# A change to a kernel

A Trainium2 kernel in raw Bass. Each change is traced through the code before it is run; then its result is given, and at the end why.

## The inputs

From the reference program:

~~~python
kernel_name = 'mk_gnn_resnorm_d2_gnn_r8_f81ab7'
~~~

The reference program's inputs, by name, type and shape:

~~~text
x: float32 [6250, 256]
src: int32 [106250]
dst: int32 [106250]
edge_weight: float32 [106250]
edge_weight_n2: float32 [106250]
L0_gnn_batch_ptr: int32 [65]
L0_gnn_W_rel: float32 [256, 256]
L0_gnn_b_rel: float32 [256]
L0_gnn_W_root: float32 [256, 256]
L0_gnn_ln1_w: float32 [256]
L0_gnn_ln1_b: float32 [256]
L0_gnn_W1: float32 [256, 256]
L0_gnn_b1: float32 [256]
L0_gnn_ln2_w: float32 [256]
L0_gnn_ln2_b: float32 [256]
L0_gnn_W2: float32 [256, 256]
L0_gnn_b2: float32 [256]
L1_gnn_gamma: float32 [256]
L1_gnn_beta: float32 [256]
L1_gnn_W_in: float32 [256, 256]
L1_gnn_b_in: float32 [256]
L1_gnn_W_out: float32 [256, 256]
L1_gnn_b_out: float32 [256]
L1_gnn_W_x2i: float32 [512, 512]
L1_gnn_b_x2i: float32 [512]
L1_gnn_W_h2h: float32 [256, 512]
~~~

## The kernel

This version passes the check below. Parts that the changes do not touch are left out, as marked.

~~~python
import concourse.bass as bass
from concourse import mybir
from contextlib import ExitStack
F32 = mybir.dt.float32
I32 = mybir.dt.int32
ALU = mybir.AluOpType
ACT = mybir.ActivationFunctionType
AX = mybir.AxisListType
ENG = mybir.EngineType
N = 6250
E = 106250
D = 256
P = 128
EPS = 1e-5
NB = -(-N // P)
NP = NB * P
LAST = N - (NB - 1) * P
UN = 8
NC = -(-E // (P * 2 * UN)) * 2 * UN
NS = -(-(NC + NB - 1) // (2 * UN)) * 2 * UN
IT = NS // (2 * UN)
TJ = -(-(NS + UN) // P)
TW = TJ * P
F = 3
AW = D + 2
KT = D // P
RING = 4
BW = 56
assert BW >= IT >= NB
def build(nc, a, out):
    ctx = ExitStack()
    with ctx:
        def sb(name, shape, dt=F32):
            return ctx.enter_context(nc.sbuf_tensor(name, shape, dt))
        sems = []
        def sem(name):
            s = ctx.enter_context(nc.semaphore(name))
            sems.append(s)
            return s
        y_dram = nc.dram_tensor("y_nodes", (NP, D), F32, kind="Internal").ap()
        list_dram = {k: nc.dram_tensor(f"{k}_list", (P * NS, F), I32, kind="Internal").ap() for k in ("dst", "src")}
        steps_dram = {k: nc.dram_tensor(f"{k}_steps", (2 * TJ, P), I32, kind="Internal").ap() for k in ("dst", "src")}
        acc_a = sb("acc_a", [P, NB * AW])
        acc_b = sb("acc_b", [P, NB * AW])
        rec = {"dst": sb("rec_dst", [P, NS, F], I32), "src": sb("rec_src", [P, NS, F], I32)}
# ... lines 46 to 48 left out
        oneh = sb("oneh", [P, RING, P])
        rec_s = sb("rec_s", [P, 2, UN, F], I32)
        rank_p = sb("rank_p", [P, NC])
        pos_i = sb("pos_i", [P, NC], I32)
        pos_s = sb("pos_s", [P, 2, UN], I32)
        sc_s = sb("sc_s", [P, 2, UN, F], I32)
        tab = {k: sb(f"tab_{k}", [1, 2 * TW], I32) for k in ("dst", "src")}
# ... lines 56 to 58 left out
        node_f = sb("node_f", [P, P])
        blk_i = sb("blk_i", [P, BW], I32)
        blk_f = sb("blk_f", [P, BW])
        blk_n = sb("blk_n", [P, BW])
# ... lines 63 to 68 left out
        off = {k: sb(f"off_{k}", [P, BW]) for k in ("dst", "src")}
# ... lines 70 to 74 left out
        flag_i = sb("flag_i", [P, 1], I32)
# ... lines 76 to 96 left out
        st6 = sb("st6", [P, 6, 6])
        mv = sb("mv", [P, 6, 2])
        rsd = sb("rsd", [P, 12])
# ... lines 100 to 110 left out
        raw = acc_a[:, 0:20 * D]
        wrel, wroot, w1T = (raw[:, k * 512:(k + 1) * 512].rearrange("p (t n) -> p t n", t=KT) for k in range(3))
        winT, woutT = (raw[:, (3 + k) * 512:(4 + k) * 512].rearrange("p (t n) -> p t n", t=KT) for k in range(2))
        wx = raw[:, 5 * 512:9 * 512].rearrange("p (t n) -> p t n", t=2 * KT)
        gd = gath[:, 0:16 * D].rearrange("p (s d) -> p s d", d=D)
        xs, xT, aggS, aggT, u1, rT, yo = (gd[:, 2 * k:2 * k + 2, :] for k in range(7))
        zs1, zs2 = gd[:, 14, :], gd[:, 15, :]
        yt, yT, s1T, s2T, hh = (gd[:, 2 * k:2 * k + 2, :] for k in range(5))
        gn = gd[:, 10:14, :]
        dd, oo = gd[:, 14, :], gd[:, 15, :]
        fo = msg[:, 0:2, 0:D]
        r3T = oneh[0:3, 0:2, :]
        sums = rec["dst"][:, :, :].rearrange("p c f -> p (c f)").bitcast(F32)[:, 0:4 * D].rearrange("p (s d) -> p s d", d=D)
        spread = [gd[:, q, :].rearrange("p (t n) -> p t n", t=KT) for q in range(2)]
        ps = [ctx.enter_context(nc.psum_tensor(f"ps{k}", [P, 512], F32)) for k in range(8)]
        s_in = sem("edges_loaded")
        s_wt = sem("weights_loaded")
        s_io = sem("iotas_made")
        s_cst = sem("constants_made")
        s_dve = sem("vector_chain")
        s_dead = sem("dead_lists_written")
        s_cnt = sem("counts_ready")
        s_tot = sem("totals_ready")
# ... lines 134 to 138 left out
        s_flag = sem("flag_ready")
        s_flt = sem("flag_summed")
        s_pos = {k: sem(f"{k}_positions_ready") for k in ("dst", "src")}
        s_stg = {k: sem(f"{k}_scatter_staged") for k in ("dst", "src")}
        s_sct = {k: [sem(f"{k}_scattered{h}") for h in range(2)] for k in ("dst", "src")}
        s_rel = {k: sem(f"{k}_list_loaded") for k in ("dst", "src")}
# ... lines 145 to 147 left out
        s_rec = sem("records_staged")
        s_gat = [sem(f"gathered{k}") for k in range(2 * UN)]
        s_msg = sem("message_scaled")
        s_oh = sem("one_hot_made")
        s_mm = sem("step_multiplied")
        s_add = sem("step_added")
        C_MSG, C_OH, C_MM, C_ADD = 2 * UN, UN, RING, RING
        s_apart = {ENG.Pool: sem("pool_waited"), ENG.DVE: sem("vector_waited")}
        s_gdt = sem("ring_and_sums_reset")
        s_sum = sem("sums_staged")
# ... lines 158 to 166 left out
        block = ctx.enter_context(nc.Block())
        def ge_(eng, s, val):
            if not isinstance(val, int) or val > 0:
                eng.wait_ge(s, val)
        def wait_apart(eng, s, val):
            eng.wait_ge(s, val)
            eng.sem_inc(s_apart[eng.engine], 1)
        def tiles(eng, body):
            body(0)
            with eng.Fori(1, (NB - 1) // 2) as i:
                body(i)
        def lists():
            return {"dst": (rec["dst"], 0), "src": (src_rec, 1)}
        def reload_list(sp, k):
            for h in range(2):
                sp.wait_ge(s_sct[k][h], 16 * NC // 2)
            sp.dma_start(rec[k][:, :, :].rearrange("p c f -> p (c f)"),
                         list_dram[k].rearrange("(p c) f -> p (c f)", p=P)).then_inc(s_rel[k], 16)
        def tile_loads(sp, t):
            sp.wait_ge(s_add, C_ADD + NS)
            sp.dma_start(xs[:, 0, :], a["x"][0:P, :]).then_inc(d["xs_loaded0"], 16)
            sp.dma_start(xT[:, 0, :].rearrange("p (t n) -> p t n", t=KT), a["xT"][:, :, 0:P]).then_inc(d["xs_loaded0"], 16)
        def tile_loads_r(sp, t, h):
            sp.wait_ge(d["o_stats"], t - 1)
            sp.dma_start(xs[:, h, :], a["x"][bass.ds(t * P, P), :]).then_inc(d[f"xs_loaded{h}"], 16)
            sp.dma_start(xT[:, h, :].rearrange("p (t n) -> p t n", t=KT),
                         a["xT"][:, :, bass.ds(t * P, P)]).then_inc(d[f"xs_loaded{h}"], 16)
        def y_store(sp, t, h):
            sp.wait_ge(d["y_ready"], t + 1)
            sp.dma_start(y_dram[bass.ds(t * P, P), :], yo[:, h, :]).then_inc(d[f"y_stored{h}"], 16)
        def yt_load(sp, t, h):
            sp.wait_ge(d["f_stats"], t + 1)
            sp.dma_start(yt[:, h, :], y_dram[bass.ds(t * P, P), :]).then_inc(d[f"yt_loaded{h}"], 16)
        def out_store(sp, t, h):
            sp.dma_start(out[bass.ds(t * P, P), :], fo[:, h, :]).then_inc(d[f"out_stored{h}"], 16)
        @block.sync
        def _(sp):
            for t, v in ((dst_i, a["dst_pc"]), (dnx_i, a["dnx_pc"]), (src_i, a["src_pc"]), (w_f, a["w_pc"]), (w2_f, a["w2_pc"])):
                sp.dma_start(t, v).then_inc(s_in, 16)
            sp.wait_ge(s_io, 2)
            for k in ("dst", "src"):
                sp.dma_start(list_dram[k].rearrange("(p c) f -> p (c f)", p=P),
                             rec["src"][:, :, :].rearrange("p c f -> p (c f)")).then_inc(s_dead, 16)
            for n, k in enumerate(("dst", "src")):
                sp.wait_ge(s_tbi, n + 1)
                sp.dma_start(steps_dram[k], stp_i[:, :]).then_inc(s_tbs, 16)
                sp.wait_ge(s_tbs, 16 * n + 16)
                sp.dma_start(tab[k][:, :], steps_dram[k].rearrange("a b -> (a b)")[None, :]).then_inc(s_tbl, 16)
            sp.wait_ge(s_flag, 1)
            uns = sp.value_load(flag_i[0:1, 0:1], min_val=0, max_val=1)
            with sp.If(uns > 0):
                reload_list(sp, "dst")
            tile_loads(sp, 0)
            def pair(i):
                for h in (1, 0):
                    t = 2 * i + (2 - h)
                    tile_loads_r(sp, t, h)
                    y_store(sp, 2 * i + (1 - h), 1 - h)
            tiles(sp, pair)
            y_store(sp, NB - 1, 0)
            reload_list(sp, "src")
            sp.wait_ge(d["y_stored0"], 16 * ((NB + 1) // 2))
            sp.wait_ge(d["y_stored1"], 16 * (NB // 2))
            sp.wait_ge(s_add, C_ADD + 3 * NS)
            yt_load(sp, 0, 0)
            def pair(i):
                for h in (1, 0):
                    yt_load(sp, 2 * i + (2 - h), h)
                    sp.wait_ge(d["f_out"], 2 * i + (2 - h))
                    out_store(sp, 2 * i + (1 - h), 1 - h)
            tiles(sp, pair)
            sp.wait_ge(d["f_out"], NB)
            sp.dma_start(out[(NB - 1) * P:N, :], fo[0:LAST, 0, :]).then_inc(d["out_stored0"], 16)
            sp.wait_ge(d["out_stored0"], 16 * ((NB + 1) // 2))
            sp.wait_ge(d["out_stored1"], 16 * (NB // 2))
        def scatter_pool(pool, k):
            pool.wait_ge(s_dead, 32)
            with pool.Fori(0, NC // (2 * UN)) as i:
                for h in range(2):
                    wait_apart(pool, s_stg[k], 4 * i + 2 * h + 2)
                    for j in range(UN):
                        nc.gpsimd.indirect_dma_start(
                            out=list_dram[k], out_offset=bass.IndirectOffsetOnAxis(ap=pos_s[:, h, j:j + 1], axis=0),
                            in_=sc_s[:, h, j, :], in_offset=None).then_inc(s_sct[k][h], 16)
        def gather_pool(pool, table, phase):
            with pool.Fori(0, IT) as i:
                for h in range(2):
                    pool.wait_ge(s_rec, phase * (NS + UN) + 2 * UN * i + UN * h + UN)
                    for j in range(UN):
                        wait_apart(pool, s_msg, phase * NS + 2 * UN * i + UN * h + j + 1)
                        nc.gpsimd.indirect_dma_start(
                            out=g_row[:, UN * h + j, 0:D], out_offset=None, in_=table,
                            in_offset=bass.IndirectOffsetOnAxis(ap=rec_s[:, h, j, 0:1], axis=0),
                        ).then_inc(s_gat[UN * h + j], 16)
        @block.gpsimd
        def _(pool):
            nc.gpsimd.iota(node_i[:, :], pattern=[[1, P]], base=0, channel_multiplier=0).then_inc(s_io, 1)
            nc.gpsimd.iota(blk_i[:, :], pattern=[[1, BW]], base=0, channel_multiplier=0)
            nc.gpsimd.iota(t_i[:, :], pattern=[[P, TJ]], base=0, channel_multiplier=1)
            nc.gpsimd.memset(rec["src"][:, :, 0], 0)
            nc.gpsimd.memset(rec["src"][:, :, 1].bitcast(F32), -1.0)
            nc.gpsimd.memset(rec["src"][:, :, 2], 0).then_inc(s_io, 1)
            nc.gpsimd.memset(rec["dst"][:, NC:NS, 0], 0)
            nc.gpsimd.memset(rec["dst"][:, NC:NS, 1].bitcast(F32), -1.0)
            nc.gpsimd.memset(rec["dst"][:, NC:NS, 2], 0)
            nc.gpsimd.memset(ones[:, :], 1.0).then_inc(s_io, 1)
            nc.gpsimd.memset(ident[:, :], 0.0).then_inc(s_io, 1)
            pool.wait_ge(s_io, 4)
            nc.gpsimd.affine_select(out=ident[:, :], in_=ident[:, :], compare_op=ALU.not_equal, fill=1.0, base=0,
                                    pattern=[[-1, P]], channel_multiplier=1)
# ... lines 277 to 283 left out
            nc.gpsimd.memset(epsc[:, :], EPS)
            nc.gpsimd.memset(mhalf[:, :], -0.5).then_inc(s_cst, 1)
            pool.wait_ge(s_flag, 1)
            uns = pool.value_load(flag_i[0:1, 0:1], min_val=0, max_val=1)
            with pool.If(uns > 0):
                scatter_pool(pool, "dst")
            gather_pool(pool, a["x"], 0)
            scatter_pool(pool, "src")
            pool.wait_ge(d["y_stored0"], 16 * ((NB + 1) // 2))
            pool.wait_ge(d["y_stored1"], 16 * (NB // 2))
            pool.wait_ge(s_gdt, 1)
            gather_pool(pool, y_dram, 1)
            gather_pool(pool, y_dram, 2)
            def h_tile(t, h):
                pool.wait_ge(d[f"yt_loaded{h}"], 8 * t + (8 if h else 16))
                pool.wait_ge(d["f_stats"], t + 1)
                nc.gpsimd.tensor_tensor(hh[:, h, :], yt[:, h, :], st_row[:, 0, :], ALU.mult).then_inc(s_hm, 1)
                pool.wait_ge(s_hm, t + 1)
                nc.gpsimd.tensor_tensor(hh[:, h, :], hh[:, h, :], st_row[:, 1, :], ALU.add).then_inc(d["h_ready"], 1)
            def rstd(t, h):
                pool.wait_ge(d["f_stats"], t + 3)
                nc.gpsimd.tensor_tensor(rsd[:, 4 + h:5 + h], mv[:, h, 1:2], epsc[:, :], ALU.add).then_inc(s_ve, 1)
                pool.wait_ge(s_ve, t + 1)
                nc.gpsimd.tensor_tensor(rsd[:, 6 + h:7 + h], rsd[:, 4 + h:5 + h], mhalf[:, :], ALU.pow).then_inc(d["f_rstd"], 1)
            def sums_tile(t, h):
                ge_(pool, d["f_transposed"], t - 1)
                for q, acc in enumerate((acc_a, acc_b)):
                    nc.gpsimd.tensor_copy(sums[:, 2 * h + q, :], acc[:, bass.ds(t * AW, D)])
                nc.gpsimd.tensor_copy(rs3s[:, h, :], rs3[:, bass.ds(t, 1), :].rearrange("p o c -> p (o c)")).then_inc(s_sum, 1)
            pool.wait_ge(d["bn_rows_copied"], 1)
            pool.wait_ge(d["rs3_ready"], 1)
            sums_tile(0, 0)
            h_tile(0, 0)
            def pair(i):
                for h in (1, 0):
                    sums_tile(2 * i + (2 - h), h)
                    h_tile(2 * i + (2 - h), h)
                    rstd(2 * i + (1 - h), 1 - h)
            tiles(pool, pair)
            rstd(NB - 1, 0)
        def scatter_act(act, k):
            src, _ = lists()[k]
            act.wait_ge(s_pos[k], 1)
            def body(i):
                for h in range(2):
                    c = 2 * UN * i + UN * h
                    ge_(act, s_sct[k][h], 16 * UN * i)
                    nc.scalar.copy(sc_s[:, h, :, :], src[:, bass.ds(c, UN), :]).then_inc(s_stg[k], 1)
                    nc.scalar.copy(pos_s[:, h, :], pos_i[:, bass.ds(c, UN)]).then_inc(s_stg[k], 1)
            body(0)
            with act.Fori(1, NC // (2 * UN)) as i:
                body(i)
        def scale_act(act, phase):
            with act.Fori(0, IT) as i:
                for s in range(2 * UN):
                    t = 2 * UN * i + s
                    act.wait_ge(s_gat[s], 16 * (IT * phase) + 16 * i + 16)
                    act.wait_ge(s_mm, phase * NS + t + 1)
                    nc.scalar.activation(msg[:, s % RING, 0:D + 1], g_row[:, s, :], ACT.Copy,
                                         scale=rec_s[:, s // UN, s % UN, 2:3].bitcast(F32)).then_inc(s_msg, 1)
        @block.scalar
        def _(act):
# ... lines 346 to 352 left out
                (wx, a["W_x2i"].rearrange("(t p) n -> p t n", p=P)),
                (wh[:, :, :], a["W_h2h"].rearrange("(t p) n -> p t n", p=P)),
                (brl[:, :], a["b_rel"]), (bio[:, 0, :], a["b_in"]), (bio[:, 1, :], a["b_out"]),
                (gb[:, 0, :], a["gamma"]), (gb[:, 1, :], a["beta"]), (bx[0:1, :], a["b_x2i"]),
                (b1row, a["b1"].broadcast_to((P, D)))]
            for k, n in enumerate(("ln1_w", "ln1_b", "ln2_w", "ln2_b", "b2")):
                raw_loads.append((rows[:, k, :], a[n].broadcast_to((P, D))))
            for t, v in raw_loads:
                act.dma_start(t, v).then_inc(s_wt, 16)
            act.wait_ge(s_flag, 1)
            uns = act.value_load(flag_i[0:1, 0:1], min_val=0, max_val=1)
            with act.If(uns > 0):
                scatter_act(act, "dst")
            scale_act(act, 0)
            def a_tile(t, h):
                act.wait_ge(d["rc_ready"], t + 1)
                act.wait_ge(d["agg_transposed"], t + 1)
                nc.scalar.activation(aggS[:, h, :], acc_a[:, bass.ds(t * AW, D)], ACT.Copy,
                                     scale=rsd[:, h:h + 1]).then_inc(d["agg_scaled"], 1)
                act.wait_ge(d["agg_transposed"], t + 3)
                act.wait_ge(d["z1_ready"], t + 1)
                nc.scalar.copy(aggT[:, h, :], ps[0][:, 0:D]).then_inc(d["aggT_copied"], 1)
                act.wait_ge(d["z1_stats"], t + 1)
                nc.scalar.activation(rsd[:, 2 + h:3 + h], mv[:, h, 1:2], ACT.Sqrt, bias=epsc[:, 0:1]).then_inc(d["z1_std"], 1)
            def b_tile(t, h):
                act.wait_ge(d["z1_norm"], t + 1)
                nc.scalar.activation(u1[:, h, :], u1[:, h, :], ACT.Relu).then_inc(d["r1_relu"], 1)
                act.wait_ge(d["r1_transposed"], t + 1)
                act.wait_ge(d["z2_ready"], t + 1)
                nc.scalar.copy(rT[:, h, :], ps[2][:, 0:D]).then_inc(d["rT_copied"], 1)
                act.wait_ge(d["z2_stats"], t + 1)
                nc.scalar.activation(rsd[:, 4 + h:5 + h], mv[:, 2 + h, 1:2], ACT.Sqrt, bias=epsc[:, 0:1]).then_inc(d["z2_std"], 1)
                act.wait_ge(d["o_stats"], t + 1)
                nc.scalar.activation(rsd[:, 6 + h:7 + h], mv[:, 4 + h, 1:2], ACT.Sqrt, bias=epsc[:, 0:1]).then_inc(d["o_std"], 1)
            a_tile(0, 0)
            def pair(i):
                for h in (1, 0):
                    a_tile(2 * i + (2 - h), h)
                    b_tile(2 * i + (1 - h), 1 - h)
            tiles(act, pair)
            b_tile(NB - 1, 0)
            act.wait_ge(d["bn_stats_ready"], 1)
            nc.scalar.activation(rsd[:, 8:8 + KT], fst[:, :, 1], ACT.Sqrt, bias=epsc[:, 0:1]).then_inc(d["bn_std"], 1)
            scatter_act(act, "src")
            act.wait_ge(s_gdt, 1)
            scale_act(act, 1)
            scale_act(act, 2)
            def c_tile(t, h):
                act.wait_ge(d["f_transposed"], t + 1)
                act.wait_ge(d["f_product"], t + 1)
                nc.scalar.copy(yT[:, h, :], ps[0][:, 0:D])
                nc.scalar.copy(s1T[:, h, :], ps[0][:, D:2 * D]).then_inc(d["f_copied_act"], 1)
            def g_tile(t, h):
                act.wait_ge(d["f_product"], t + 3)
                act.wait_ge(d["f_stats"], t + 1)
                nc.scalar.activation(gn[:, 2 * h, :], ps[2 + h][:, 0:D], ACT.Sigmoid)
                nc.scalar.activation(gn[:, 2 * h + 1, :], ps[2 + h][:, D:2 * D], ACT.Tanh).then_inc(d["gates_ready"], 1)
            c_tile(0, 0)
            def pair(i):
                for h in (1, 0):
                    c_tile(2 * i + (2 - h), h)
                    g_tile(2 * i + (1 - h), 1 - h)
            tiles(act, pair)
            g_tile(NB - 1, 0)
        def steps_pe(pe, phase):
            with pe.Fori(0, IT) as i:
                for s in range(2 * UN):
                    t = 2 * UN * i + s
                    pe.wait_ge(s_oh, C_OH + phase * NS + t + 1)
                    pe.wait_ge(s_msg, C_MSG + phase * NS + t + 1)
                    pe.wait_ge(s_add, phase * NS + t + 1)
                    nc.tensor.matmul(ps[s % RING][:, 0:AW], oneh[:, s % RING, :], msg[:, s % RING, :],
                                     start=True, stop=True).then_inc(s_mm, 1)
        @block.tensor
        def _(pe):
            pe.wait_ge(s_cst, 1)
            def totals(n):
                pe.wait_ge(s_cnt, n + 1)
                nc.tensor.matmul(ps[6][:, 0:BW], ones[:, :], cnt[:, :], start=True, stop=True)
                nc.tensor.matmul(ps[6][:, 64:64 + BW], ltri[:, :], cnt[:, :], start=True, stop=True).then_inc(s_tot, 1)
                if n == 0:
                    pe.wait_ge(s_flt, 1)
                    nc.tensor.matmul(ps[6][:, 128:129], ones[:, :], bad[:, :], start=True, stop=True).then_inc(s_tot, 1)
                pe.wait_ge(s_tr, n + 1)
                nc.tensor.transpose(ps[7][0:2 * TJ, 0:P], stp[:, 0:2 * TJ], ident[:, :]).then_inc(s_trd, 1)
            totals(0)
            pe.wait_ge(s_wt, 16 * 20)
            pe.wait_ge(s_fwc, 1)
            for lhs, k0 in ((wrel, 0), (wroot, 1)):
                for m in range(KT):
                    for k in range(KT):
                        last = nc.tensor.matmul(ps[k0][:, m * D:(m + 1) * D], lhs[:, k, m * P:(m + 1) * P], w1T[:, k, :],
                                                start=(k == 0), stop=(k == KT - 1))
                last.then_inc(s_fw, 1)
            for k in range(KT):
                last = nc.tensor.matmul(ps[2][:, 0:D], brb[:, k, :], w1T[:, k, :], start=(k == 0), stop=(k == KT - 1))
            last.then_inc(s_fw, 1)
            n = 1
            for q, lhs in enumerate((winT, woutT)):
                for m in range(KT):
# ... lines 453 to 455 left out
                    for k in range(KT):
                        last = nc.tensor.matmul(ps[bank][:, :], lhs[:, k, m * P:(m + 1) * P], wx[:, q * KT + k, :],
                                                start=(k == 0), stop=(k == KT - 1))
                    last.then_inc(s_fw, 1)
            for q in range(2):
                for k in range(KT):
                    nc.tensor.matmul(ps[5][0:3, :], sel3[:, q, k, :], wx[:, q * KT + k, :], start=(q == 0 and k == 0), stop=False)
            nc.tensor.matmul(ps[5][0:3, :], one3[0:1, :], bx[0:1, :], start=False, stop=True).then_inc(s_fw, 1)
            totals(1)
            pe.wait_ge(s_az, 1)
            steps_pe(pe, 0)
            def a_tile(t, h):
                pe.wait_ge(d["agg_scaled"], t + 1)
                pe.wait_ge(d["aggT_copied"], t + 1)
                for k in range(KT):
                    last = nc.tensor.transpose(ps[0][:, k * P:(k + 1) * P], aggS[:, h, k * P:(k + 1) * P], ident[:, :])
                last.then_inc(d["agg_transposed"], 1)
                pe.wait_ge(d[f"xs_loaded{h}"], 16 * t + (16 if h else 32))
                pe.wait_ge(d["aggT_copied"], t + 2)
                pe.wait_ge(d["z1_stats"], t)
                for k in range(KT):
                    nc.tensor.matmul(ps[1][:, 0:D], xT[:, h, k * P:(k + 1) * P], wQ[:, k, :], start=(k == 0), stop=False)
                for k in range(KT):
                    last = nc.tensor.matmul(ps[1][:, 0:D], aggT[:, h, k * P:(k + 1) * P], wP[:, k, :], start=False, stop=(k == KT - 1))
                last.then_inc(d["z1_ready"], 1)
            def b_tile(t, h):
                pe.wait_ge(d["r1_relu"], t + 1)
                pe.wait_ge(d["rT_copied"], t)
                for k in range(KT):
                    last = nc.tensor.transpose(ps[2][:, k * P:(k + 1) * P], u1[:, h, k * P:(k + 1) * P], ident[:, :])
                last.then_inc(d["r1_transposed"], 1)
                pe.wait_ge(d["rT_copied"], t + 1)
                pe.wait_ge(d["z2_stats"], t)
                for k in range(KT):
                    last = nc.tensor.matmul(ps[3][:, 0:D], rT[:, h, k * P:(k + 1) * P], w2T[:, k, :], start=(k == 0), stop=(k == KT - 1))
                last.then_inc(d["z2_ready"], 1)
                pe.wait_ge(d["y_ready"], t + 1)
                pe.wait_ge(d["y_statted"], t)
                for k in range(KT):
                    last = nc.tensor.transpose(ps[4][:, k * P:(k + 1) * P], yo[:, h, k * P:(k + 1) * P], ident[:, :])
                last.then_inc(d["y_transposed"], 1)
            a_tile(0, 0)
            def pair(i):
                for h in (1, 0):
                    a_tile(2 * i + (2 - h), h)
                    b_tile(2 * i + (1 - h), 1 - h)
# ... lines 502 to 517 left out
            def c_tile(t, h):
                pe.wait_ge(d[f"yt_loaded{h}"], 8 * t + (8 if h else 16))
                pe.wait_ge(d["f_copied_act"], t)
                pe.wait_ge(d["f_copied_dve"], t)
                for k in range(KT):
                    nc.tensor.transpose(ps[0][:, k * P:(k + 1) * P], yt[:, h, k * P:(k + 1) * P], ident[:, :])
                pe.wait_ge(s_sum, t + 1)
                for q in range(2):
                    for k in range(KT):
                        nc.tensor.transpose(ps[(q + 1) // 2][:, ((q + 1) % 2 * KT + k) * P:((q + 1) % 2 * KT + k + 1) * P],
                                            sums[:, 2 * h + q, k * P:(k + 1) * P], ident[:, :])
                nc.tensor.transpose(ps[1][0:3, 2 * D - P:2 * D], rs3s[:, h, :], ident[:, :]).then_inc(d["f_transposed"], 1)
# ... lines 530 to 540 left out
            def pair(i):
                for h in (1, 0):
                    c_tile(2 * i + (2 - h), h)
                    m_tile(2 * i + (1 - h), 1 - h)
# ... lines 545 to 547 left out
        def _(dve):
            v = nc.vector
            chain = [0, 0]
            def link(ins, apart=False):
                chain[0] += 1
                ins.then_inc(s_dve, 1)
                if apart:
                    wait_apart(dve, s_dve, chain[1] + chain[0])
                else:
                    dve.wait_ge(s_dve, chain[1] + chain[0])
            class looped:
                def __init__(self, n, per):
                    self.n, self.per = n, per
                def start(self, i):
                    self.at = chain[0]
                    chain[1] = i * self.per
                def end(self):
                    assert chain[0] - self.at == self.per, (chain[0] - self.at)
                    chain[0] = self.at + self.n * self.per
                    chain[1] = 0
# ... lines 568 to 584 left out
            def records(k, key_i, row_i, wt):
                r = lists()[k][0]
                link(v.tensor_copy(r[:, 0:NC, 0], row_i))
                link(v.tensor_copy(r[:, 0:NC, 1].bitcast(F32), key_i))
                link(v.tensor_copy(r[:, 0:NC, 2].bitcast(F32), wt))
                link(v.tensor_single_scalar(shr, key_i, 7, ALU.arith_shift_right))
                link(v.tensor_copy(blk[k], shr))
            def counts(k):
                lp = looped(NB, 1)
                with dve.Fori(0, NB) as b:
                    lp.start(b)
                    link(v.tensor_scalar(mask, blk[k], blk_f[:, bass.ds(b, 1)], None, ALU.is_equal, ALU.add,
                                         accum_out=cnt[:, bass.ds(b, 1)]))
                    lp.end()
            def shifted(o, x):
                link(v.tensor_copy(twi[:, :], x))
                link(v.tensor_single_scalar(twi[:, :], twi[:, :], 7, ALU.arith_shift_right))
                link(v.tensor_copy(o, twi[:, :]))
            def step_tables(k, n):
                T = lambda q: tw[:, q, :]
# ... lines 605 to 642 left out
                if n:
                    dve.wait_ge(s_tbs, 16 * n)
                v.tensor_copy(stp_i[:, :], ps[7][0:2 * TJ, 0:P]).then_inc(s_tbi, 1)
            def rank_block(k, b):
                link(v.tensor_scalar(mask, blk[k], blk_f[:, bass.ds(b, 1)], None, ALU.is_equal))
                link(v.tensor_tensor_scan(scan, mask, mask, off[k][:, bass.ds(b, 1)], ALU.add, ALU.max), True)
                link(v.copy_predicated(rank_p[:, :], mask.bitcast(I32), scan))
            def positions(k):
                link(v.tensor_scalar(scan, rank_p[:, :], 1.0, None, ALU.subtract))
                link(v.tensor_copy(shr, scan))
                mi = mask.bitcast(I32)
                link(v.tensor_single_scalar(mi, shr, P - 1, ALU.bitwise_and))
                link(v.tensor_single_scalar(shr, shr, 7, ALU.arith_shift_right))
                link(v.scalar_tensor_tensor(pos_i[:, :], mi, float(NS), shr, ALU.mult, ALU.add))
                dve.sem_inc(s_pos[k], 1)
# ... lines 658 to 664 left out
            link(v.tensor_scalar(flag[:, :], ps[6][:, 128:129], 1.0, None, ALU.min))
            v.tensor_copy(flag_i[:, :], flag[:, :]).then_inc(s_flag, 1)
            step_tables("dst", 0)
            records("src", src_i, dst_i, w2_f)
# ... lines 669 to 677 left out
            dve.wait_ge(s_fw, 3)
            v.tensor_tensor(cb[:, :], ps[2][:, 0:D], b1row, ALU.add).then_inc(s_fwc, 1)
            for n in range(4):
                dve.wait_ge(s_fw, 4 + n)
# ... lines 682 to 688 left out
            step_tables("src", 1)
            dve.wait_ge(s_flag, 1)
            uns = dve.value_load(flag_i[0:1, 0:1], min_val=0, max_val=1)
            keep = chain[0]
# ... lines 693 to 695 left out
                    lp.start(b)
                    rank_block("dst", b)
                    lp.end()
                positions("dst")
                dve.wait_ge(s_rel["dst"], 16)
                used = chain[0] - keep
            with dve.If(uns < 1):
                dve.sem_inc(s_dve, used)
            dve.wait_ge(s_dve, chain[0])
            def stage(k, phase, g, half):
                dve.wait_ge(s_msg, phase * NS + UN * g + UN)
                dve.wait_ge(s_oh, phase * NS + UN * g)
                vals = nc.values_load_multi_w_load_instructions(
                    tab[k][0:1, bass.ds(UN * g, UN)], engines=[ENG.DVE], min_val=0, max_val=NS - 1,
                    skip_runtime_bounds_check_because="the table is clamped to its list")[1]
                for j in range(UN):
                    v.tensor_copy(rec_s[:, half, j, :], rec[k][:, bass.ds(vals[j], 1), :].rearrange("p o f -> p (o f)")
                                  ).then_inc(s_rec, 1)
            def sum_steps(k, acc, phase, extra=None, per=0):
                dve.wait_ge(s_tbl, 32)
                stage0(k, phase)
                lp = looped(IT, per)
                with dve.Fori(0, IT) as i:
                    lp.start(i)
                    for h in range(2):
                        g = 2 * i + h
                        stage(k, phase, g + 1, 1 - h)
                        vals = nc.values_load_multi_w_load_instructions(
                            tab[k][0:1, bass.ds(TW + UN * g, UN)], engines=[ENG.DVE], min_val=0, max_val=NB - 1,
                            skip_runtime_bounds_check_because="the table counts the blocks' ends, of which there are NB - 1")[1]
                        def hot(j):
                            t = UN * g + j
                            r = (UN * h + j) % RING
                            dve.wait_ge(s_mm, phase * NS + t + 1)
                            if j == 0:
                                dve.wait_ge(s_rec, phase * (NS + UN) + UN * g + UN)
                            v.tensor_scalar(oneh[:, r, :], node_f[:, :], blk_n[:, bass.ds(vals[j], 1)],
                                            rec_s[:, h, j, 1:2].bitcast(F32), ALU.add, ALU.is_equal).then_inc(s_oh, 1)
                        def add(j):
                            t = UN * g + j
                            r = (UN * h + j) % RING
                            dve.wait_ge(s_add, phase * NS + t + RING)
                            dve.wait_ge(s_mm, phase * NS + t + RING + 1)
                            o = acc[:, bass.ds(vals[j] * AW, AW)]
                            v.tensor_tensor(o, o, ps[r][:, 0:AW], ALU.add).then_inc(s_add, 1)
                        LAG = 3
                        for j in range(UN):
                            hot(j)
                            if j >= LAG:
                                add(j - LAG)
                        for j in range(UN - LAG, UN):
                            add(j)
                    if extra is not None:
                        extra(i)
                    lp.end()
            def stage0(k, phase):
                if phase:
                    dve.wait_ge(s_rec, phase * (NS + UN))
                    dve.wait_ge(s_msg, phase * NS + 2 * UN)
                    dve.wait_ge(s_oh, phase * NS + UN)
                vals = nc.values_load_multi_w_load_instructions(
                    tab[k][0:1, 0:UN], engines=[ENG.DVE], min_val=0, max_val=NS - 1,
                    skip_runtime_bounds_check_because="the table is clamped to its list")[1]
                for j in range(UN):
                    v.tensor_copy(rec_s[:, 0, j, :], rec[k][:, bass.ds(vals[j], 1), :].rearrange("p o f -> p (o f)")
                                  ).then_inc(s_rec, 1)
            sum_steps("dst", acc_a, 0, extra=lambda i: rank_block("src", i), per=3)
            positions("src")
            def norm(o, z, q, w, b, rs):
                link(v.reciprocal(rsd[:, rs:rs + 1], rsd[:, rs:rs + 1]))
                link(v.scalar_tensor_tensor(z, z, mv[:, q, 0:1], w, ALU.subtract, ALU.mult))
                return v.scalar_tensor_tensor(o, z, rsd[:, rs:rs + 1], b, ALU.mult, ALU.add)
            def count_tile(t, h):
                ge_(dve, d["agg_scaled"], t)
                link(v.tensor_scalar(rsd[:, h:h + 1], acc_a[:, bass.ds(t * AW + D + 1, 1)], 1.0, None, ALU.max))
                v.reciprocal(rsd[:, h:h + 1], rsd[:, h:h + 1]).then_inc(d["rc_ready"], 1)
            def a_tile(t, h):
                count_tile(t, h)
                dve.wait_ge(d["z1_ready"], t + 3)
                link(v.tensor_tensor(zs1, ps[1][:, 0:D], cb[:, :], ALU.add))
                link(v.bn_stats(st6[:, h, :], zs1), True)
                v.bn_aggr(mv[:, h, :], st6[:, h, :]).then_inc(d["z1_stats"], 1)
                dve.wait_ge(d["z1_std"], t + 1)
                ge_(dve, d["r1_transposed"], t - 1)
                norm(u1[:, h, :], zs1, h, rows[:, 0, :], rows[:, 1, :], 2 + h).then_inc(d["z1_norm"], 1)
            def b_tile(t, h):
                dve.wait_ge(d["z2_ready"], t + 3)
                link(v.tensor_tensor(zs2, ps[3][:, 0:D], rows[:, 4, :], ALU.add))
                link(v.bn_stats(st6[:, 2 + h, :], zs2), True)
                v.bn_aggr(mv[:, 2 + h, :], st6[:, 2 + h, :]).then_inc(d["z2_stats"], 1)
                dve.wait_ge(d["z2_std"], t + 1)
                link(norm(zs2, zs2, 2 + h, rows[:, 2, :], rows[:, 3, :], 4 + h))
                link(v.scalar_tensor_tensor(zs2, zs2, 0.0, xs[:, h, :], ALU.max, ALU.add))
                link(v.bn_stats(st6[:, 4 + h, :], zs2), True)
                v.bn_aggr(mv[:, 4 + h, :], st6[:, 4 + h, :]).then_inc(d["o_stats"], 1)
                dve.wait_ge(d["o_std"], t + 1)
                link(v.reciprocal(rsd[:, 6 + h:7 + h], rsd[:, 6 + h:7 + h]))
                ge_(dve, d[f"y_stored{h}"], 8 * t - (8 if h else 0))
                v.tensor_scalar(yo[:, h, :], zs2, mv[:, 4 + h, 0:1], rsd[:, 6 + h:7 + h], ALU.subtract, ALU.mult).then_inc(d["y_ready"], 1)
            def y_stats(t, last):
                dve.wait_ge(d["y_transposed"], t + 1)
                m = LAST if last else P
                for k in range(KT):
                    ins = v.bn_stats(stats[:, k, bass.ds(t, 1), :].rearrange("p o c -> p (o c)"), ps[4][:, k * P:k * P + m])
                ins.then_inc(d["y_statted"], 1)
            PER = 2 * (1 + 2 + 2 + 2 + 3 + 1 + 1 + 1)
            def pair(i):
                for h in (1, 0):
                    a_tile(2 * i + (2 - h), h)
                    b_tile(2 * i + (1 - h), 1 - h)
                    y_stats(2 * i + (1 - h), False)
# ... lines 807 to 837 left out
            for h in range(2):
                dve.wait_ge(s_sct["src"][h], 16 * NC // 2)
            dve.wait_ge(s_stg["src"], 2 * NC // UN)
            v.memset(acc_b[:, :], 0.0)
            dve.wait_ge(d["y_stored0"], 16 * ((NB + 1) // 2))
# ... lines 843 to 845 left out
            sum_steps("dst", acc_a, 1)
            dve.wait_ge(s_rel["src"], 16)
            sum_steps("src", acc_b, 2)
            dve.wait_ge(s_add, C_ADD + 3 * NS)
            for q, acc in enumerate((acc_a, acc_b)):
                ins = v.tensor_copy(rs3[:, :, q:q + 1], acc[:, :].rearrange("p (b c) -> p b c", c=AW)[:, :, D:D + 1])
            ins.then_inc(d["rs3_ready"], 1)
            def c_tile(t, h):
                dve.wait_ge(d["f_transposed"], t + 1)
                dve.wait_ge(d["f_product"], t + 1)
                v.tensor_copy(s2T[:, h, :], ps[1][:, 0:D])
                v.tensor_copy(r3T[:, h, :], ps[1][0:3, 2 * D - P:2 * D]).then_inc(d["f_copied_dve"], 1)
            def o_tile(t, h):
                g_, n_ = gn[:, 2 * h, :], gn[:, 2 * h + 1, :]
                dve.wait_ge(d["gates_ready"], t + 3)
                dve.wait_ge(d["h_ready"], t + 1)
                link(v.tensor_tensor(dd, hh[:, h, :], n_, ALU.subtract))
                link(v.tensor_tensor(dd, dd, g_, ALU.mult))
                link(v.tensor_tensor(oo, n_, yt[:, h, :], ALU.add))
                link(v.tensor_tensor(oo, oo, dd, ALU.add))
                link(v.bn_stats(st6[:, h, :], oo), True)
                v.bn_aggr(mv[:, h, :], st6[:, h, :]).then_inc(d["f_stats"], 1)
                dve.wait_ge(d["f_rstd"], t + 1)
                ge_(dve, d[f"out_stored{h}"], 8 * t - (8 if h else 0))
                v.tensor_scalar(fo[:, h, :], oo, mv[:, h, 0:1], rsd[:, 6 + h:7 + h], ALU.subtract, ALU.mult).then_inc(d["f_out"], 1)
            c_tile(0, 0)
            def pair(i):
                for h in (1, 0):
                    c_tile(2 * i + (2 - h), h)
                    o_tile(2 * i + (1 - h), 1 - h)
            pair(0)
            lp = looped((NB - 1) // 2 - 1, 10)
            with dve.Fori(1, (NB - 1) // 2) as i:
                lp.start(i - 1)
                pair(i)
                lp.end()
            o_tile(NB - 1, 0)
def kernel(**inputs):
    import numpy as np
    import concourse.bacc as bacc
    from concourse.bass_utils import run_bass_kernel_spmd
    g = {k: np.asarray(v) for k, v in inputs.items()}
    def edges(v, fill, shift=0):
        full = np.full(NC * P + 1, fill, v.dtype)
        full[:E] = v
        return np.ascontiguousarray(full[shift:shift + NC * P].reshape(NC, P).T)
    x = np.zeros((NP, D), g["x"].dtype)
    x[:N] = g["x"]
    def column(v):
        return np.ascontiguousarray(v.reshape(-1, P).T)
    def row(v):
        return np.ascontiguousarray(v[None, :])
    arrays = {
        "x": x, "xT": np.ascontiguousarray(x.T.reshape(KT, P, NP).transpose(1, 0, 2)),
        "src_pc": edges(g["src"], NP - 1), "dst_pc": edges(g["dst"], NP - 1), "dnx_pc": edges(g["dst"], NP - 1, 1),
        "w_pc": edges(g["edge_weight"], 0), "w2_pc": edges(g["edge_weight_n2"], 0),
        "W_rel": g["L0_gnn_W_rel"], "W_root": g["L0_gnn_W_root"],
        "W1T": np.ascontiguousarray(g["L0_gnn_W1"].T), "W2T": np.ascontiguousarray(g["L0_gnn_W2"].T),
        "W_inT": np.ascontiguousarray(g["L1_gnn_W_in"].T), "W_outT": np.ascontiguousarray(g["L1_gnn_W_out"].T),
        "W_x2i": g["L1_gnn_W_x2i"], "W_h2h": g["L1_gnn_W_h2h"],
        "b_rel": column(g["L0_gnn_b_rel"]), "b_in": column(g["L1_gnn_b_in"]), "b_out": column(g["L1_gnn_b_out"]),
        "gamma": column(g["L1_gnn_gamma"]), "beta": column(g["L1_gnn_beta"]),
        "b_x2i": row(g["L1_gnn_b_x2i"]), "b1": row(g["L0_gnn_b1"]), "b2": row(g["L0_gnn_b2"]),
        "ln1_w": row(g["L0_gnn_ln1_w"]), "ln1_b": row(g["L0_gnn_ln1_b"]),
        "ln2_w": row(g["L0_gnn_ln2_w"]), "ln2_b": row(g["L0_gnn_ln2_b"]),
    }
    nc = bacc.Bacc("TRN2", target_bir_lowering=False, num_devices=1)
    ins = {k: nc.dram_tensor(k, v.shape, mybir.dt.from_np(v.dtype), kind="ExternalInput").ap() for k, v in arrays.items()}
    out = nc.dram_tensor("out", (N, D), F32, kind="ExternalOutput").ap()
    build(nc, ins, out)
    r = run_bass_kernel_spmd(nc, [arrays], core_ids=[0])
    return r.results[0]["out"]
~~~

## The check

Each version is built for the chip and then run in the instruction-level simulator with its race detector on. The run must end, and the outputs must be finite and agree with the reference within bounds. A version can fail by a data race, a semaphore race, a deadlock, NaN or inf, wrong values, a read of memory that it has not written, or a refusal by the build. The simulator fills memory that was never written with NaN and refuses most reads of bytes that still belong to an earlier tile.

## Change 1, to the kernel above

~~~diff
--- before.py
+++ after.py
@@ -19,11 +19,12 @@
 NC = -(-E // (P * 2 * UN)) * 2 * UN
 NS = -(-(NC + NB - 1) // (2 * UN)) * 2 * UN
 IT = NS // (2 * UN)
-TJ = -(-(NS + UN) // P)
+TJ = -(-(NS + 12) // P)
 TW = TJ * P
 F = 3
 AW = D + 2
 KT = D // P
+AHEAD = 12
 RING = 4
 BW = 56
 assert BW >= IT >= NB
@@ -117,10 +118,11 @@
         zs1, zs2 = gd[:, 14, :], gd[:, 15, :]
         yt, yT, s1T, s2T, hh = (gd[:, 2 * k:2 * k + 2, :] for k in range(5))
         gn = gd[:, 10:14, :]
-        dd, oo = gd[:, 14, :], gd[:, 15, :]
+        dd = gd[:, 14, :]
         fo = msg[:, 0:2, 0:D]
         r3T = oneh[0:3, 0:2, :]
         sums = rec["dst"][:, :, :].rearrange("p c f -> p (c f)").bitcast(F32)[:, 0:4 * D].rearrange("p (s d) -> p s d", d=D)
+        oo = rec["dst"][:, :, :].rearrange("p c f -> p (c f)").bitcast(F32)[:, 4 * D:6 * D].rearrange("p (s d) -> p s d", d=D)
         spread = [gd[:, q, :].rearrange("p (t n) -> p t n", t=KT) for q in range(2)]
         ps = [ctx.enter_context(nc.psum_tensor(f"ps{k}", [P, 512], F32)) for k in range(8)]
         s_in = sem("edges_loaded")
@@ -198,6 +200,7 @@
             sp.wait_ge(d["f_stats"], t + 1)
             sp.dma_start(yt[:, h, :], y_dram[bass.ds(t * P, P), :]).then_inc(d[f"yt_loaded{h}"], 16)
         def out_store(sp, t, h):
+            sp.wait_ge(d["f_out"], t + 1)
             sp.dma_start(out[bass.ds(t * P, P), :], fo[:, h, :]).then_inc(d[f"out_stored{h}"], 16)
         @block.sync
         def _(sp):
@@ -232,27 +235,37 @@
             def pair(i):
                 for h in (1, 0):
                     yt_load(sp, 2 * i + (2 - h), h)
-                    sp.wait_ge(d["f_out"], 2 * i + (2 - h))
-                    out_store(sp, 2 * i + (1 - h), 1 - h)
+                    if h == 0 or not isinstance(i, int):
+                        out_store(sp, 2 * i - h, h)
             tiles(sp, pair)
+            out_store(sp, NB - 2, 1)
             sp.wait_ge(d["f_out"], NB)
             sp.dma_start(out[(NB - 1) * P:N, :], fo[0:LAST, 0, :]).then_inc(d["out_stored0"], 16)
             sp.wait_ge(d["out_stored0"], 16 * ((NB + 1) // 2))
             sp.wait_ge(d["out_stored1"], 16 * (NB // 2))
         def scatter_pool(pool, k):
+            src = lists()[k][0]
             pool.wait_ge(s_dead, 32)
-            with pool.Fori(0, NC // (2 * UN)) as i:
+            pool.wait_ge(s_pos[k], 1)
+            def body(i):
                 for h in range(2):
+                    c = 2 * UN * i + UN * h
+                    ge_(pool, s_sct[k][h], 16 * UN * i)
+                    nc.gpsimd.tensor_copy(sc_s[:, h, :, :], src[:, bass.ds(c, UN), :]).then_inc(s_stg[k], 1)
+                    nc.gpsimd.tensor_copy(pos_s[:, h, :], pos_i[:, bass.ds(c, UN)]).then_inc(s_stg[k], 1)
                     wait_apart(pool, s_stg[k], 4 * i + 2 * h + 2)
                     for j in range(UN):
                         nc.gpsimd.indirect_dma_start(
                             out=list_dram[k], out_offset=bass.IndirectOffsetOnAxis(ap=pos_s[:, h, j:j + 1], axis=0),
                             in_=sc_s[:, h, j, :], in_offset=None).then_inc(s_sct[k][h], 16)
+            body(0)
+            with pool.Fori(1, NC // (2 * UN)) as i:
+                body(i)
         def gather_pool(pool, table, phase):
             with pool.Fori(0, IT) as i:
                 for h in range(2):
-                    pool.wait_ge(s_rec, phase * (NS + UN) + 2 * UN * i + UN * h + UN)
                     for j in range(UN):
+                        pool.wait_ge(s_rec, phase * (NS + AHEAD) + 2 * UN * i + UN * h + j + 1)
                         wait_apart(pool, s_msg, phase * NS + 2 * UN * i + UN * h + j + 1)
                         nc.gpsimd.indirect_dma_start(
                             out=g_row[:, UN * h + j, 0:D], out_offset=None, in_=table,
@@ -314,25 +327,18 @@
             pool.wait_ge(d["rs3_ready"], 1)
             sums_tile(0, 0)
             h_tile(0, 0)
+            sums_tile(1, 1)
             def pair(i):
                 for h in (1, 0):
-                    sums_tile(2 * i + (2 - h), h)
+                    if not (isinstance(i, int) and 2 * i + 3 - h >= NB):
+                        sums_tile(2 * i + (3 - h), 1 - h)
                     h_tile(2 * i + (2 - h), h)
                     rstd(2 * i + (1 - h), 1 - h)
-            tiles(pool, pair)
+            pair(0)
+            with pool.Fori(1, (NB - 1) // 2 - 1) as i:
+                pair(i)
+            pair((NB - 1) // 2 - 1)
             rstd(NB - 1, 0)
-        def scatter_act(act, k):
-            src, _ = lists()[k]
-            act.wait_ge(s_pos[k], 1)
-            def body(i):
-                for h in range(2):
-                    c = 2 * UN * i + UN * h
-                    ge_(act, s_sct[k][h], 16 * UN * i)
-                    nc.scalar.copy(sc_s[:, h, :, :], src[:, bass.ds(c, UN), :]).then_inc(s_stg[k], 1)
-                    nc.scalar.copy(pos_s[:, h, :], pos_i[:, bass.ds(c, UN)]).then_inc(s_stg[k], 1)
-            body(0)
-            with act.Fori(1, NC // (2 * UN)) as i:
-                body(i)
         def scale_act(act, phase):
             with act.Fori(0, IT) as i:
                 for s in range(2 * UN):
@@ -359,10 +365,6 @@
                 raw_loads.append((rows[:, k, :], a[n].broadcast_to((P, D))))
             for t, v in raw_loads:
                 act.dma_start(t, v).then_inc(s_wt, 16)
-            act.wait_ge(s_flag, 1)
-            uns = act.value_load(flag_i[0:1, 0:1], min_val=0, max_val=1)
-            with act.If(uns > 0):
-                scatter_act(act, "dst")
             scale_act(act, 0)
             def a_tile(t, h):
                 act.wait_ge(d["rc_ready"], t + 1)
@@ -393,7 +395,6 @@
             b_tile(NB - 1, 0)
             act.wait_ge(d["bn_stats_ready"], 1)
             nc.scalar.activation(rsd[:, 8:8 + KT], fst[:, :, 1], ACT.Sqrt, bias=epsc[:, 0:1]).then_inc(d["bn_std"], 1)
-            scatter_act(act, "src")
             act.wait_ge(s_gdt, 1)
             scale_act(act, 1)
             scale_act(act, 2)
@@ -702,45 +703,45 @@
             with dve.If(uns < 1):
                 dve.sem_inc(s_dve, used)
             dve.wait_ge(s_dve, chain[0])
-            def stage(k, phase, g, half):
-                dve.wait_ge(s_msg, phase * NS + UN * g + UN)
-                dve.wait_ge(s_oh, phase * NS + UN * g)
-                vals = nc.values_load_multi_w_load_instructions(
-                    tab[k][0:1, bass.ds(UN * g, UN)], engines=[ENG.DVE], min_val=0, max_val=NS - 1,
-                    skip_runtime_bounds_check_because="the table is clamped to its list")[1]
-                for j in range(UN):
-                    v.tensor_copy(rec_s[:, half, j, :], rec[k][:, bass.ds(vals[j], 1), :].rearrange("p o f -> p (o f)")
-                                  ).then_inc(s_rec, 1)
+            def load_table(k, at, top):
+                return nc.values_load_multi_w_load_instructions(
+                    tab[k][0:1, bass.ds(at, UN)], engines=[ENG.DVE], min_val=0, max_val=top,
+                    skip_runtime_bounds_check_because="the chip clamps chunks to the list, and counts blocks up to the last")[1]
+            def stage(k, chunk, slot):
+                v.tensor_copy(rec_s[:, slot // UN, slot % UN, :],
+                              rec[k][:, bass.ds(chunk, 1), :].rearrange("p o f -> p (o f)")).then_inc(s_rec, 1)
             def sum_steps(k, acc, phase, extra=None, per=0):
+                LAG = 3
                 dve.wait_ge(s_tbl, 32)
-                stage0(k, phase)
+                if phase:
+                    dve.wait_ge(s_rec, phase * (NS + AHEAD))
+                    dve.wait_ge(s_mm, phase * NS + RING)
+                for g in range(-(-AHEAD // UN)):
+                    chunks = load_table(k, UN * g, NS - 1)
+                    for j in range(min(UN, AHEAD - UN * g)):
+                        stage(k, chunks[j], UN * g + j)
                 lp = looped(IT, per)
                 with dve.Fori(0, IT) as i:
                     lp.start(i)
                     for h in range(2):
                         g = 2 * i + h
-                        stage(k, phase, g + 1, 1 - h)
-                        vals = nc.values_load_multi_w_load_instructions(
-                            tab[k][0:1, bass.ds(TW + UN * g, UN)], engines=[ENG.DVE], min_val=0, max_val=NB - 1,
-                            skip_runtime_bounds_check_because="the table counts the blocks' ends, of which there are NB - 1")[1]
+                        chunks = load_table(k, UN * g + AHEAD, NS - 1)
+                        blocks = load_table(k, TW + UN * g, NB - 1)
                         def hot(j):
                             t = UN * g + j
-                            r = (UN * h + j) % RING
                             dve.wait_ge(s_mm, phase * NS + t + 1)
-                            if j == 0:
-                                dve.wait_ge(s_rec, phase * (NS + UN) + UN * g + UN)
-                            v.tensor_scalar(oneh[:, r, :], node_f[:, :], blk_n[:, bass.ds(vals[j], 1)],
+                            v.tensor_scalar(oneh[:, (UN * h + j) % RING, :], node_f[:, :], blk_n[:, bass.ds(blocks[j], 1)],
                                             rec_s[:, h, j, 1:2].bitcast(F32), ALU.add, ALU.is_equal).then_inc(s_oh, 1)
                         def add(j):
                             t = UN * g + j
-                            r = (UN * h + j) % RING
                             dve.wait_ge(s_add, phase * NS + t + RING)
                             dve.wait_ge(s_mm, phase * NS + t + RING + 1)
-                            o = acc[:, bass.ds(vals[j] * AW, AW)]
-                            v.tensor_tensor(o, o, ps[r][:, 0:AW], ALU.add).then_inc(s_add, 1)
-                        LAG = 3
+                            o = acc[:, bass.ds(blocks[j] * AW, AW)]
+                            v.tensor_tensor(o, o, ps[(UN * h + j) % RING][:, 0:AW], ALU.add).then_inc(s_add, 1)
                         for j in range(UN):
+                            dve.wait_ge(s_rec, phase * (NS + AHEAD) + UN * g + j + 1)
                             hot(j)
+                            stage(k, chunks[j], (UN * h + j + AHEAD) % (2 * UN))
                             if j >= LAG:
                                 add(j - LAG)
                         for j in range(UN - LAG, UN):
@@ -748,17 +749,6 @@
                     if extra is not None:
                         extra(i)
                     lp.end()
-            def stage0(k, phase):
-                if phase:
-                    dve.wait_ge(s_rec, phase * (NS + UN))
-                    dve.wait_ge(s_msg, phase * NS + 2 * UN)
-                    dve.wait_ge(s_oh, phase * NS + UN)
-                vals = nc.values_load_multi_w_load_instructions(
-                    tab[k][0:1, 0:UN], engines=[ENG.DVE], min_val=0, max_val=NS - 1,
-                    skip_runtime_bounds_check_because="the table is clamped to its list")[1]
-                for j in range(UN):
-                    v.tensor_copy(rec_s[:, 0, j, :], rec[k][:, bass.ds(vals[j], 1), :].rearrange("p o f -> p (o f)")
-                                  ).then_inc(s_rec, 1)
             sum_steps("dst", acc_a, 0, extra=lambda i: rank_block("src", i), per=3)
             positions("src")
             def norm(o, z, q, w, b, rs):
@@ -861,18 +851,21 @@
                 dve.wait_ge(d["h_ready"], t + 1)
                 link(v.tensor_tensor(dd, hh[:, h, :], n_, ALU.subtract))
                 link(v.tensor_tensor(dd, dd, g_, ALU.mult))
-                link(v.tensor_tensor(oo, n_, yt[:, h, :], ALU.add))
-                link(v.tensor_tensor(oo, oo, dd, ALU.add))
-                link(v.bn_stats(st6[:, h, :], oo), True)
+                link(v.tensor_tensor(oo[:, h, :], n_, yt[:, h, :], ALU.add))
+                link(v.tensor_tensor(oo[:, h, :], oo[:, h, :], dd, ALU.add))
+                link(v.bn_stats(st6[:, h, :], oo[:, h, :]), True)
                 v.bn_aggr(mv[:, h, :], st6[:, h, :]).then_inc(d["f_stats"], 1)
+            def n_tile(t, h):
                 dve.wait_ge(d["f_rstd"], t + 1)
                 ge_(dve, d[f"out_stored{h}"], 8 * t - (8 if h else 0))
-                v.tensor_scalar(fo[:, h, :], oo, mv[:, h, 0:1], rsd[:, 6 + h:7 + h], ALU.subtract, ALU.mult).then_inc(d["f_out"], 1)
+                v.tensor_scalar(fo[:, h, :], oo[:, h, :], mv[:, h, 0:1], rsd[:, 6 + h:7 + h], ALU.subtract, ALU.mult).then_inc(d["f_out"], 1)
             c_tile(0, 0)
             def pair(i):
                 for h in (1, 0):
                     c_tile(2 * i + (2 - h), h)
                     o_tile(2 * i + (1 - h), 1 - h)
+                    if h == 0 or not isinstance(i, int):
+                        n_tile(2 * i - h, h)
             pair(0)
             lp = looped((NB - 1) // 2 - 1, 10)
             with dve.Fori(1, (NB - 1) // 2) as i:
@@ -880,6 +873,8 @@
                 pair(i)
                 lp.end()
             o_tile(NB - 1, 0)
+            n_tile(NB - 2, 1)
+            n_tile(NB - 1, 0)
 def kernel(**inputs):
     import numpy as np
     import concourse.bacc as bacc
~~~

### Trace

1. Hunks in order.
- `TJ` from `NS + 12`, new `AHEAD = 12`.
- `oo` moves from `gd[:, 15]` to two slots in `rec["dst"]`, floats 4D to 6D.
- `out_store` gets its own `f_out` wait; the SP pair stores `2*i - h`, with a tail store of tile `NB - 2`.
- `scatter_pool` now also makes the copies into `sc_s` and `pos_s`; `scatter_act` and ACT's flag read go.
- `gather_pool` waits `s_rec` per step.
- Pool's `sums_tile` runs one tile ahead, with the last pair peeled.
- `stage` copies one record, 12 steps ahead; `stage0` goes.
- `o_tile` is split into `o_tile` and `n_tile`.

2. Constants. NC = 52 * 16 = 832, NB = 49, NS = 880, IT = 55. `TJ` was ceil(888/128) = 7 and is ceil(892/128) = 7, so table shapes stay. The last table read starts at 8*109 + 12 = 884 and ends at 891, below TW = 896. `step_tables` is partly left out; its width does not change.

3. Are `rec_s` slots overwritten too early? Step t uses slot t % 16. The preload fills slots 0 to 11. At step t the copy fills slot (t+12) % 16, last used by step t-4. Just before it, `hot` waits `s_mm >= phase*NS + t + 1`; the count starts at RING = 4 (PE waits and C_MM fit this), so matmuls up to t-4 are complete. Matmul t-4 waited for that step's `s_oh` and `s_msg`, and the activation waited for `s_gat`. All three readers (one-hot, scale, gather offsets) are therefore done. At t = 0 to 3, slots 12 to 15 have no earlier user in the same phase. At t = 879 slot 11 belonged to 875, whose matmul is covered.

4. Do the counts of `s_rec` agree? Each phase adds 12 + 880 = 892 = NS + AHEAD. Pool's wait for t = 0 is 1, for t = 440 is 441, for t = 879 is 880; phase 1 starts at 893. Steps 880 to 891 are staged in slots 0 to 11 and never gathered. Before the next phase's preload DVE waits `s_rec >= phase*892` and `s_mm >= phase*NS + RING`, which means every old matmul is done. That covers the removed `s_msg` and `s_oh` waits. Only DVE increments `s_rec`, in its order.

5. Can the lookahead stall? Gather t needs the copy made at DVE step t-12. Before that, DVE needs matmuls and adds only of still earlier steps; `add(j-3)` follows `hot(j)`, so its one-hot exists. At j = 7 the three tail adds need one-hots 5 to 7, already issued, and gathers staged earlier. PE's `s_add` wait for t needs add t-4, which DVE issues before needing matmul t. No cycle.

6. Registers: `chunks` and `blocks` now live together, 16 values on DVE instead of 8. The allocator's limit is not in the code; a residual doubt only. Both are python lists read within the same h.

7. Scatter on Pool. `tensor_copy` reads and writes SBUF only, legal for GpSimd. For i = 0 the copies raise `s_stg` to 2, and the wait is 2; h = 1: 4 against 4; i = 51: 208 against 208. DVE's later wait `2 * NC // UN` is 208. Before rewriting half h, `ge_(pool, s_sct[k][h], 16*UN*i)` asks for 128*i, all increments of that half so far. The Trainium skill's DMA page says only the full count means the data landed; here the count is always full, so other increments cannot fill it. The total 52*128 = 6656 equals `16 * NC // 2`.

8. Does body(0) for src overwrite `sc_s` while dst scatters still read it? Pool waits `s_pos["src"]`; DVE raised it after waiting `s_rel["dst"]`, and SP's reload waited both `s_sct["dst"]` totals. Closed; with the flag 0 there were no dst scatters. The GPSIMD page warns that consecutive Pool instructions are no barrier between cores; the DMA reads of the copies follow `wait_apart(pool, s_stg[k], ...)`, so the warning is met.

9. The src scatter now starts before the A/B tiles end. It reads `src_rec` and `pos_i`. `src_rec` is defined in left-out lines; the memset of `acc_b` waits on `s_stg["src"]` and `s_sct["src"]`, so that later clobber is still ordered. Printed a_tile and b_tile code writes neither `pos_i` nor `acc_b`. The reload of `rec["src"]` may also land earlier, but after `y_store(NB - 1)`; printed users of `rec["src"]` before phase 2 are gone by then, and phase 2 waits `s_rel["src"]`. Lines 807 to 837 are not printed.

10. Is int32 copying on Pool exact for float bits? The GPSIMD page says the ordinary elementwise path computes in fp32. If a same-dtype copy did so, an int32 of about 1e9 would move by at most 32 units in steps of 64, a relative weight error near 4e-6; keys are small whole numbers with zero low bits, and indices are small. Either reading stays near the reference.

11. `oo`: floats 1024 to 1535 of 2640, beside `sums` at 0 to 1023. The last reads of `rec["dst"]` are phase 1's copies, earlier on DVE and followed by waits on `s_rec`. DVE writes `oo[:, h]` before `bn_stats` reads it, with a link between.

12. DVE tile order. Pair 0: c1, o0, c2, o1, n0. Pair 1: c3, o2, n1, c4, o3, n2. Pair 23 ends with n46; the tail is o48, n47, n48. Every tile gets one n. Links per pair remain 10. `mv[:, h]` and `oo[:, h]` of tile t are rewritten by o(t+2), after n(t) in a strict FIFO queue with linked instructions between. Pool's rstd(t+2), which rewrites `rsd[:, 6+h]`, waits `f_stats >= t + 5`, raised by o(t+2), hence after n(t). o(t+2) also follows n(t)'s wait `f_rstd >= t+1`, so Pool's `mv` read is done.

13. SP. Pair 0: loads 1, 2, store 0. Pair 1: load 3, store 1, load 4, store 2. Pair 23: load 47, store 45, load 48, store 46; then 47, then 48. Store T-2 comes after load T; n(T-2) needs c(T) at most, whose load is issued. Load T sits behind store T-3, and n(T-3) needs o(T-2) and c(T-1), both earlier. n47 asks `out_stored1 >= 368`, 23 stores (1 to 45); n48 asks 384, 24 stores (0 to 46). Final counts 25 and 24 stores match.

14. Pool. Prologue sums 0, h0, sums 1. Pair i: sums 2i+2, h(2i+1), rstd 2i, sums 2i+3, h(2i+2), rstd(2i+1). The loop ends at i = 22 with sums 47; pair 23 makes sums 48 and skips 49. `sums_tile(t)` waits `f_transposed >= t-1`, transposes of t-2 complete, so slot reuse is safe. Those need load t-2 and so n(t-5), and rstd(t-5) precedes sums t on Pool. h(48) needs load 48, thus n45, thus rstd 45, which is earlier. No cycle in the printed waits; m_tile's definition is left out.

15. Forecast. The riskiest new access is the `rec_s` overwrite twelve steps ahead, closed by `dve.wait_ge(s_mm, phase * NS + t + 1)` in `hot`. The earlier src scatter rests partly on unprinted aliases and the register load on the builder. Nothing printed breaks, so a pass is expected.

Verdict before the run: it passes the check (chance of passing: 80 in 100).

### Result

The version passed the check.

## Why change 1 passed

A near version deadlocked:

~~~text
DeadlockException: Deadlock detected!
simulate(): machine quiescent with 5 timeline(s) still parked — deadlock:
  Core 0: SP waits for DVE, DVE waits for PE, PE waits for SP.
  The program has branches, so an instruction said to be still to come may never run.
  Core 0: SP is stuck at I-156 (DMACopy, kernel.py:203): f_out (Sem194) is 0 and must be >= 1. DVE I-5093 (TensorScalarPtr, kernel.py:859) would add 1, but comes 11 instructions after I-5075, where DVE is stuck; 4 more instructions would add to it.
[cut]
~~~

From that version to this one:

~~~diff
--- before.py
+++ after.py
@@ -201,4 +201,5 @@
             sp.dma_start(yt[:, h, :], y_dram[bass.ds(t * P, P), :]).then_inc(d[f"yt_loaded{h}"], 16)
         def out_store(sp, t, h):
+            sp.wait_ge(d["f_out"], t + 1)
             sp.dma_start(out[bass.ds(t * P, P), :], fo[:, h, :]).then_inc(d[f"out_stored{h}"], 16)
         @block.sync
@@ -235,7 +236,8 @@
                 for h in (1, 0):
                     yt_load(sp, 2 * i + (2 - h), h)
-                    sp.wait_ge(d["f_out"], 2 * i + (2 - h))
-                    out_store(sp, 2 * i + (1 - h), 1 - h)
+                    if h == 0 or not isinstance(i, int):
+                        out_store(sp, 2 * i - h, h)
             tiles(sp, pair)
+            out_store(sp, NB - 2, 1)
             sp.wait_ge(d["f_out"], NB)
             sp.dma_start(out[(NB - 1) * P:N, :], fo[0:LAST, 0, :]).then_inc(d["out_stored0"], 16)
~~~

The change moves `n_tile(0)` behind `c_tile(2)`: DVE's first pair runs c1, o0, c2, o1, n0. The first `f_out` therefore needs load 2. The danger is an SP queue that waits for `f_out` before it issues that load.

The near version does this. After `yt_load` of tile 1 it runs `sp.wait_ge(d["f_out"], 2 * i + (2 - h))`, which is 1 at `i = 0`, `h = 1`. Load 2 stands behind that wait. PE's `c_tile(2)` needs load 2, DVE's needs PE's `f_transposed`, and `n_tile(0)` comes later. The message shows this ring: SP stuck with `f_out` 0, needing 1; DVE waits for PE, PE waits for SP. That DVE is parked at c2 is likely; the message does not name its wait.

Here `if h == 0 or not isinstance(i, int):` with `out_store(sp, 2 * i - h, h)` puts load 2 before store 0. From pair 1 on, load T precedes store T-2, and n(T-2) needs no tile load past T. The wait `sp.wait_ge(d["f_out"], t + 1)` inside `out_store` keeps each store behind its own result. The rule is in the code: SP waits in program order, so it must issue a load before waiting on anything that needs it.

On a chip. No chip run of this version is shown, and a pass in the simulator leaves that open.

The trace in hindsight. The forecast was right. Steps 12 and 13 decide it: they write out the DVE and SP orders, put load 2 before store 0, and show that n(T-2) needs "c(T) at most". Recounted: 368 is 23 stores, 384 is 24, and the final counts of 25 and 24 hold. 

The pass settles, for the check only, step 6's doubt about registers, step 9's about unprinted aliases and early scatter, and step 14's about m_tile. Step 10 left open how Pool copies int32 and argued that either way would do; the pass shows only that the values stay within bounds. Step 15 ranked the `rec_s` overwrite as riskiest, while the near version's failure lay in SP's order.

To carry over. When a consumer is delayed by a pipeline stage, write out the loading queue's order beside it for the first pair and a steady pair, and check that no load stands behind a wait for a result that now needs that load.
